# A change to a kernel

A Trainium2 kernel in raw Bass. Each change is traced through the code before it is run; then its result is given, and at the end why.

## The inputs

From the reference program:

~~~python
kernel_name = 'mk_seq_preln_d1_jaxref_r4_292138'
_drawn_inputs = setup_inputs
def setup_inputs(seed: int=0):
    np.random.seed(seed)
    _w = jnp.asarray
    def _L0_attn_setup():
        import jax, jax.numpy as jnp
        import numpy as np
        DIM = 256
        N_HEADS = 16
        HEAD_DIM = DIM // N_HEADS
        D_LATENT = 64
        B, T = (1, 1024)
        key = jax.random.key(seed)
        ks = jax.random.split(key, 6)
        s = 0.02
        return {'x': jax.random.normal(ks[0], (B, T, DIM), dtype=jnp.float32), 'W_DKV': jax.random.normal(ks[1], (DIM, D_LATENT), dtype=jnp.float32) * s, 'W_UK': jax.random.normal(ks[2], (D_LATENT, DIM), dtype=jnp.float32) * s, 'W_UV': jax.random.normal(ks[3], (D_LATENT, DIM), dtype=jnp.float32) * s, 'W_UQ': jax.random.normal(ks[4], (DIM, DIM), dtype=jnp.float32) * s, 'W_O': jax.random.normal(ks[5], (DIM, DIM), dtype=jnp.float32) * s}
    _L0_attn_in = _L0_attn_setup()
    def _L0_ffn_setup():
        import jax, jax.numpy as jnp
        import numpy as np
        D_MODEL = 256
        D_FF = 512
        NUM_EXPERTS = 8
        TOP_K = 2
        BATCH, SEQ = (2, 512)
        key = jax.random.key(seed)
        ks = jax.random.split(key, 5)
        s = 0.02
        x = jax.random.normal(ks[0], (BATCH, SEQ, D_MODEL), jnp.float32)
        Wr = jax.random.normal(ks[1], (D_MODEL, NUM_EXPERTS), jnp.float32) * s
        temp = jnp.ones((1,), jnp.float32)
        W1 = jax.random.normal(ks[2], (NUM_EXPERTS, D_MODEL, 2 * D_FF), jnp.float32) * s
        b1 = jnp.zeros((NUM_EXPERTS, 2 * D_FF), jnp.float32)
        W2 = jax.random.normal(ks[3], (NUM_EXPERTS, D_FF, D_MODEL), jnp.float32) * s
        b2 = jnp.zeros((NUM_EXPERTS, D_MODEL), jnp.float32)
        return {'x': x, 'Wr': Wr, 'temp': temp, 'W1': W1, 'b1': b1, 'W2': W2, 'b2': b2}
    _L0_ffn_in = _L0_ffn_setup()
    _d = {'L0_attn_x': _L0_attn_in['x'], 'L0_attn_W_DKV': _L0_attn_in['W_DKV'], 'L0_attn_W_UK': _L0_attn_in['W_UK'], 'L0_attn_W_UV': _L0_attn_in['W_UV'], 'L0_attn_W_UQ': _L0_attn_in['W_UQ'], 'L0_attn_W_O': _L0_attn_in['W_O'], 'L0_ffn_Wr': _L0_ffn_in['Wr'], 'L0_ffn_temp': _L0_ffn_in['temp'], 'L0_ffn_W1': _L0_ffn_in['W1'], 'L0_ffn_b1': _L0_ffn_in['b1'], 'L0_ffn_W2': _L0_ffn_in['W2'], 'L0_ffn_b2': _L0_ffn_in['b2']}
    _x0 = _d['L0_attn_x']
    _d['L0_attn_x'] = jax.random.normal(jax.random.fold_in(jax.random.key(seed), 1), (4, 1024, 256), dtype=_x0.dtype)
    del _x0
    return _d
def setup_inputs(seed=0):
    import zlib
    import numpy as np
    out = dict(_drawn_inputs(seed))
    spreads = {'L0_ffn_b1': (0.0, 0.8), 'L0_ffn_b2': (0.0, 0.8)}
    factors = {'L0_attn_W_DKV': 8.0,
     'L0_attn_W_UK': 8.0,
     'L0_attn_W_UV': 8.0,
     'L0_attn_W_UQ': 8.0,
     'L0_attn_W_O': 8.0,
     'L0_ffn_W1': 3.029,
     'L0_ffn_W2': 3.007}
    for name, (base, spread) in spreads.items():
        noise = np.random.default_rng([zlib.crc32(name.encode()), seed]).standard_normal(out[name].shape)
        drawn = base * np.exp(spread * noise) if base else spread * noise
        out[name] = jnp.asarray(drawn.astype(out[name].dtype))
    for name, factor in factors.items():
        out[name] = (out[name] * factor).astype(out[name].dtype)
    return out
~~~

## The kernel

This version passes the check below. Parts that the changes do not touch are left out, as marked.

~~~python
from contextlib import ExitStack
import concourse.bass as bass
from concourse import mybir
F32 = mybir.dt.float32
BF16 = mybir.dt.bfloat16
I32 = mybir.dt.int32
U32 = mybir.dt.uint32
ALU = mybir.AluOpType
ACT = mybir.ActivationFunctionType
AX = mybir.AxisListType
P = 128
BATCH, SEQ, D = 4, 1024, 256
NTOK = BATCH * SEQ
DC = D // P
LAT = 64
HEADS, HD = 16, 16
QUAD = 4
NQUAD = BATCH * HEADS // QUAD
CHUNK = 512
# ... lines 20 to 32 left out
def project_phase(nc, dram, x, w_dkv, w_uk, w_uv, w_uq):
    with ExitStack() as ctx:
        def sb(name, shape, dt=F32):
            return ctx.enter_context(nc.sbuf_tensor(name, shape, dt))
        def ps(name, shape, dt=F32):
            return ctx.enter_context(nc.psum_tensor(name, shape, dt))
        def sem(name):
            return ctx.enter_context(nc.semaphore(name))
        def pair(make, name, *rest):
            return [make(f"{name}{p}", *rest) for p in range(2)]
        ident = sb("a_ident", [P, P])
# ... lines 44 to 100 left out
        def _(pool):
            nc.gpsimd.memset(ident[:], 0.0).then_inc(ident0, 1)
# ... lines 103 to 111 left out
        def _(act):
            with act.Fori(0, NCHUNK // 2) as it:
                for p in range(2):
# ... lines 115 to 117 left out
                    nc.scalar.activation(xnT[:].rearrange("p c n -> p (c n)"), tv_ps[:],
                                         ACT.Copy).then_inc(xnT_ok, 1)
                    act.wait_ge(qk_ps_ok, it * 2 + p + 1)
                    act.wait_ge(part_out[p], (it + 1) * 32)
                    nc.scalar.activation(part[p][:, :, 0, :], qk_ps[:], ACT.Copy).then_inc(part1_ok, 1)
                    act.wait_ge(rest_ok, it * 2 + p + 2)
                    nc.scalar.activation(part[p][:, :, 1, :], rest[p][:], ACT.Copy).then_inc(part2_ok, 1)
                    act.wait_ge(part3_ok, it * 2 + p + 1)
                    for s, to in ((0, dram["q_parts"]), (1, dram["k_parts"])):
                        act.dma_start(to[:, :, :, bass.ds((it * 2 + p) * CHUNK, CHUNK)].rearrange(
                            "c g q n -> q c g n"), part[p][:, DC * s:DC * s + DC, :, :]).then_inc(part_out[p], 16)
# ... lines 129 to 135 left out
        def _(dve):
            for p in range(2):
                dve.sem_inc(x_free[p], 1)
                dve.sem_inc(part_out[p], 32)
                dve.sem_inc(v_st[p], 16)
            dve.sem_inc(rest_ok, 1)
            dve.sem_inc(v_ok, 1)
            with dve.Fori(0, NCHUNK // 2) as it:
                for p in range(2):
                    dve.wait_ge(x_ok[p], (it + 1) * 16)
                    dve.sem_inc(stats_turn, 1)
                    n = it * (2 * LN_STEPS) + p * LN_STEPS
                    for t in range(TPC):
                        last = nc.vector.bn_stats(stats[:, t, :], x_in[p][:, t, :])
                    last.then_inc(ln_chain, 1)
                    dve.wait_ge(ln_chain, n + 1)
                    dve.sem_inc(stats_turn, 1)
                    for t in range(TPC):
                        last = nc.vector.bn_aggr(mean_var[:, t, :], stats[:, t, :])
                    last.then_inc(ln_chain, 1)
                    dve.wait_ge(ln_chain, n + 2)
                    nc.vector.tensor_scalar(var_eps[:], mean_var[:, :, 1], EPS, None, ALU.add).then_inc(ln_chain, 1)
# ... lines 158 to 160 left out
                    nc.vector.tensor_tensor(newton[:], root[:], root[:], ALU.mult).then_inc(ln_chain, 1)
                    dve.wait_ge(ln_chain, n + 4)
                    nc.vector.tensor_tensor(newton[:], newton[:], var_eps[:], ALU.mult).then_inc(ln_chain, 1)
                    dve.wait_ge(ln_chain, n + 5)
                    nc.vector.tensor_scalar(newton[:], newton[:], -0.5, 1.5, ALU.mult, ALU.add).then_inc(ln_chain, 1)
                    dve.wait_ge(ln_chain, n + 6)
                    nc.vector.tensor_tensor(rstd[:], root[:], newton[:], ALU.mult).then_inc(ln_chain, 1)
                    dve.wait_ge(ln_chain, n + 7)
                    for t in range(TPC):
                        last = nc.vector.tensor_scalar(xn[p][:, t, :], x_in[p][:, t, :], mean_var[:, t, 0:1],
                                                       rstd[:, t:t + 1], ALU.subtract, ALU.mult)
                    last.then_inc(xn_ok[p], 1)
                    dve.wait_ge(xn_ok[p], it + 1)
                    dve.sem_inc(x_free[p], 1)
# ... lines 175 to 183 left out
        def _(pe):
            pe.wait_ge(ident_ok, 1)
            pe.wait_ge(w_in, 64)
            with pe.Fori(0, NCHUNK // 2) as it:
                for p in range(2):
                    pe.wait_ge(xn_ok[p], it + 1)
                    pe.wait_ge(v_ok, it * 2 + p + 1)
                    for c in range(DC):
                        for t in range(TPC):
                            last = nc.tensor.transpose(tv_ps[:, c * CHUNK + t * P:c * CHUNK + (t + 1) * P],
                                                       xn[p][:, t, c * P:(c + 1) * P], ident[:])
                    last.then_inc(xT_ps_ok, 1)
                    pe.wait_ge(xnT_ok, it * 2 + p + 1)
                    for c in range(DC):
                        last = nc.tensor.matmul(ckv_ps[0:LAT, :], wdkv[:, c, :], xnT[:, c, :], start=(c == 0),
                                                stop=(c == DC - 1))
                    last.then_inc(ckv_ps_ok, 1)
                    pe.wait_ge(rest_ok, it * 2 + p + 1)
                    for m in range(DC):
                        for c in range(DC):
                            nc.tensor.matmul(qk_ps[:, m, :], wuq[:, c, m * P:(m + 1) * P], xnT[:, c, :],
                                             start=(c == 0), stop=(c == DC - 1))
                    pe.wait_ge(ckvT_ok, it * 2 + p + 1)
                    for m in range(DC):
                        last = nc.tensor.matmul(qk_ps[:, DC + m, :], wuk[:, m * P:(m + 1) * P], ckvT[:],
                                                start=True, stop=True)
                    last.then_inc(qk_ps_ok, 1)
                    for t in range(TPC):
                        last = nc.tensor.matmul(tv_ps[:, t * D:(t + 1) * D], ckvT[:, t * P:(t + 1) * P], wuv[:],
                                                start=True, stop=True)
                    last.then_inc(v_ps_ok, 1)
HALF = 512
PER_HALF = HALF // P
UNITS = QT + PER_HALF
def prob_unit(u):
# ... lines 219 to 221 left out
    first = max(0, (j - PER_HALF) * P)
    return j, 1, first, HALF - first, j >= PER_HALF
# ... lines 224 to 231 left out
def attention_phase(nc, dram):
# ... lines 233 to 238 left out
    with ExitStack() as ctx:
        def sb(name, shape, dt=F32):
            return ctx.enter_context(nc.sbuf_tensor(name, shape, dt))
        def ps(name, shape, dt=F32):
            return ctx.enter_context(nc.psum_tensor(name, shape, dt))
        def sem(name):
            return ctx.enter_context(nc.semaphore(name))
        def several(make, n, name, *rest):
            return [make(f"{name}{p}", *rest) for p in range(n)]
        ident = sb("b_ident", [P, P], BF16)
# ... lines 249 to 275 left out
        rows_ok = sem("b_rows_ok")
# ... lines 277 to 285 left out
        def _(sp):
            def load(g):
                b, w = divmod(g, RING)
                if g >= RING:
                    sp.wait_ge(prob_sc_ok, PER_QUAD * (g - RING + 1))
                for stack, parts, order in ((q_st[w], dram["q_parts"], Q_PART), (k_st[w], dram["k_parts"], K_PART)):
                    c, first = divmod(w * QUAD * HD, P)
                    for row, g3 in enumerate(order):
                        sp.dma_start(stack[row * HD:(row + 1) * HD, :, :],
                                     parts[c, g3, first:first + QUAD * HD, b * SEQ:(b + 1) * SEQ].rearrange(
                                         "(h r) n -> r h n", h=QUAD)).then_inc(
                            stack_ok[w], 16)
                if g >= 2:
                    sp.wait_ge(v_aug_ok, g - 1)
                sp.dma_start(v_in[g % 2][:], dram["v"].rearrange("(b t p) d -> b p t d", b=BATCH, p=P)[
                    b, :, :, w * QUAD * HD:(w + 1) * QUAD * HD]).then_inc(v_in_ok[g % 2], 16)
            def store(g):
                sp.wait_ge(acc_out[1], g + 1)
                sp.dma_start(dram["ctx"][g], ctx_out[g % 2][:]).then_inc(ctx_st[g % 2], 16)
            load(0)
            for s in range(-2, NQUAD + 1):
                if s + 3 < NQUAD:
                    load(s + 3)
                if s >= 1:
                    store(s - 1)
                if 0 <= s + 1 < NQUAD:
                    g = s + 1
                    sp.wait_ge(rows_ok, g + 1)
# ... lines 314 to 319 left out
        def _(pool):
            for n, t in enumerate((ident, mask_max, mask_prob)):
                nc.gpsimd.memset(t[:], 0.0).then_inc(const0, 1)
            pool.wait_ge(const0, 3)
            nc.gpsimd.affine_select(out=ident[:], in_=ident[:], compare_op=ALU.not_equal, fill=1.0, base=0,
# ... lines 325 to 366 left out
        def _(act):
            def acc_copy(g, half):
# ... lines 369 to 371 left out
                nc.scalar.activation(ctx_out[g % 2][:, half * HALF:(half + 1) * HALF], acc_ps[half][:],
                                     ACT.Copy).then_inc(acc_out[half], 1)
            def rows_copy(g):
# ... lines 375 to 377 left out
                nc.scalar.activation(max_rows[g % 2][:], rows_ps[:], ACT.Copy).then_inc(rows_ok, 1)
# ... lines 379 to 400 left out
        def _(pe):
            def max_scores(g, u, h):
# ... lines 403 to 412 left out
                if diagonal:
                    mm = nc.tensor.matmul(out[:, width - P:width], ident[:], mask_max[:], start=False, stop=True)
                mm.then_inc(max_sc_ok, 1)
            def prob_scores(g, u, h):
                j, half, first, width, diagonal = prob_unit(u)
# ... lines 418 to 423 left out
                q0 = half * HALF + first
                mm = nc.tensor.matmul(out[:, 0:width], k_st[g % RING][0:MAXROWS, h, j * P:(j + 1) * P],
                                      q_st[g % RING][0:MAXROWS, h, q0:q0 + width], start=True, stop=not diagonal)
                if diagonal:
                    mm = nc.tensor.matmul(out[:, 0:P], ident[:], mask_prob[:], start=False, stop=True)
                mm.then_inc(prob_sc_ok, 1)
            def products(unit):
                g, u = divmod(unit, UNITS)
                j, half, first, width, _ = prob_unit(u)
# ... lines 433 to 437 left out
                for h in range(QUAD):
                    mm = nc.tensor.matmul(acc_ps[half][32 * h:32 * h + 2 * HD, first:first + width],
# ... lines 440 to 443 left out
            def max_rows_transposed(g):
                pe.wait_ge(max_part_ok, g + 1)
                if g >= 1:
                    pe.wait_ge(rows_ok, g)
                nc.tensor.transpose(rows_ps[:], max_part[:].rearrange("p a n -> p (a n)"), ident[:]).then_inc(
# ... lines 449 to 452 left out
                for u in range(UNITS):
                    if u == 3 and 0 <= s + 1 < NQUAD:
                        max_rows_transposed(s + 1)
                    for h in range(QUAD):
                        if s + 2 < NQUAD:
                            max_scores(s + 2, u, h)
                        if s >= 0:
                            prob_scores(s, u, h)
                    unit = s * UNITS + u - LAG
                    if unit >= 0:
                        products(unit)
            for unit in range(NQUAD * UNITS - LAG, NQUAD * UNITS):
                products(unit)
EXPERTS, TOP, FF = 8, 2, 512
FC = FF // P
BT = SEQ // P
# ... lines 469 to 476 stand in the diff
    with ExitStack() as ctx:
        def sb(name, shape, dt=F32):
            return ctx.enter_context(nc.sbuf_tensor(name, shape, dt))
        w_sb = (sb("m_w1", [P, EXPERTS, DC, 2 * FF]), sb("m_w2", [P, EXPERTS, FC, D]))
        tile_expert = sb("m_tile_expert", [1, SLOT_TILES + 1], I32)
        tile_row = sb("m_tile_row", [1, SLOT_TILES + 1], I32)
        w_in = ctx.enter_context(nc.semaphore("m_w_in"))
        route_phase(nc, dram, x, w_o, w_r, temp, w1, w2, w_sb, w_in, tile_expert, tile_row, out)
        expert_phase(nc, dram, w_sb, w_in, b1, b2, tile_expert, tile_row, out)
def route_phase(nc, dram, x, w_o, w_r, temp, w1, w2, w_sb, w_in, tile_expert, tile_row, out):
    BIG = 3.0e38
    QUADS = HEADS // QUAD
    with ExitStack() as ctx:
        def sb(name, shape, dt=F32):
            return ctx.enter_context(nc.sbuf_tensor(name, shape, dt))
        def ps(name, shape, dt=F32):
            return ctx.enter_context(nc.psum_tensor(name, shape, dt))
        def sem(name):
            return ctx.enter_context(nc.semaphore(name))
        def pair(make, name, *rest):
            return [make(f"{name}{p}", *rest) for p in range(2)]
        ident = sb("c_ident", [P, P])
        wo = sb("c_wo", [P, DC, D])
        wr = sb("c_wr", [P, DC, EXPERTS])
# ... lines 501 to 503 left out
        x_in = sb("c_x_in", [P, BT, D])
        inv_den = pair(sb, "c_inv_den", [P, HEADS])
        heads = pair(sb, "c_heads", [P, D])
        headsT = pair(sb, "c_headsT", [P, D])
        x2 = sb("c_x2", [P, BT, D])
# ... lines 509 to 515 left out
        slot_row = [pair(sb, f"c_slot_row{p}_", [P, BT, ROW]) for p in range(2)]
        xnT = pair(sb, "c_xnT", [P, DC, P])
        tokens = [P, BT, EXPERTS]
# ... lines 519 to 530 left out
        slot = pair(sb, "r_slot", [P, TOP, BT], I32)
        token_f = sb("r_token_f", [P, BT])
        chosen = sb("r_chosen", [P, EXPERTS, BT], BF16)
        before = sb("r_before", [P, P], BF16)
        ones = sb("r_ones", [P, P], BF16)
        ones_row = sb("r_ones_row", [P, EXPERTS * BT])
        running = sb("r_running", [P, EXPERTS, BT])
        place = sb("r_place", [P, EXPERTS, BT])
        count = sb("r_count", [P, EXPERTS])
        start = sb("r_start", [P, EXPERTS])
        base = sb("r_base", [P, EXPERTS])
        region = sb("r_region", [P, EXPERTS])
        pad_row = sb("r_pad_row", [P, SPARE, ROW])
        pad_slot_f = sb("r_pad_slot_f", [P, EXPERTS])
        pad_slot = sb("r_pad_slot", [P, EXPERTS], I32)
        partition = sb("r_partition", [P, 1])
        count_i = sb("r_count_i", [P, EXPERTS], I32)
        tiles_i = sb("r_tiles_i", [P, EXPERTS], I32)
        tiles = sb("r_tiles", [P, EXPERTS])
        tiles_end = sb("r_tiles_end", [P, EXPERTS])
        jump = sb("r_jump", [P, EXPERTS])
        tile_index = sb("r_tile_index", [P, SLOT_TILES + 1, EXPERTS])
        passed = sb("r_passed", [P, SLOT_TILES + 1, EXPERTS])
        tile_f = sb("r_tile_f", [P, SLOT_TILES + 1])
        rows_ps = pair(ps, "c_rows_ps", [P, QUADS, P])
        headsT_ps = pair(ps, "c_headsT_ps", [P, D])
        proj_ps = ps("c_proj_ps", [P, D])
        xnT_ps = pair(ps, "c_xnT_ps", [P, D])
        router_ps = ps("c_router_ps", [P, 3, EXPERTS * BT])
# ... lines 560 to 567 left out
        rows_ok = sem("c_rows_ok")
# ... lines 569 to 575 left out
        step = sem("c_step")
# ... lines 577 to 595 left out
        def _(sp):
# ... lines 597 to 599 left out
            for b in range(BATCH):
                if b:
                    sp.wait_ge(rows_ok, b * BT)
                sp.dma_start(ctx_in[:], dram["ctx"][b * QUADS:(b + 1) * QUADS, :, :].rearrange(
# ... lines 604 to 617 left out
            sp.dma_start(out[NTOK:OUT_ROWS, :], pad_row[:, 0, 0:D]).then_inc(spare_st, 16)
            sp.dma_start(dram["rows"][EXPERTS * REGION:EXPERTS * REGION + SPARE * P, :].rearrange(
# ... lines 620 to 623 left out
        def _(pool):
            nc.gpsimd.memset(ident[:], 0.0).then_inc(zeroed, 1)
# ... lines 626 to 628 left out
            nc.gpsimd.affine_select(out=ident[:], in_=ident[:], compare_op=ALU.not_equal, fill=1.0, base=0,
# ... lines 630 to 632 left out
            for tile, pattern, base0, by in ((order, [[0, BT], [-1, EXPERTS]], EXPERTS, 0),
                                             (token_f, [[P, BT]], 0, 1),
                                             (tile_index, [[1, SLOT_TILES + 1], [0, EXPERTS]], 0, 0),
                                             (region, [[REGION, EXPERTS]], 0, 0),
# ... lines 637 to 639 left out
            nc.gpsimd.iota(pad_row[:, :, ROW_ID:ROW].bitcast(I32), [[0, SPARE], [0, 1]], base=NTOK,
                           channel_multiplier=1).then_inc(pad_row_ok, 1)
            for b in range(BATCH):
                pool.wait_ge(slot_ok, b + 1)
                pool.wait_ge(copy_ok, b + 1)
                for t in range(BT):
                    for k in range(TOP):
                        nc.gpsimd.indirect_dma_start(
                            out=dram["rows"], out_offset=bass.IndirectOffsetOnAxis(ap=slot[b % 2][:, k, t:t + 1], axis=0),
                            in_=slot_row[b % 2][k][:, t, :], in_offset=None).then_inc(scattered[b % 2], 16)
            pool.wait_ge(pad_row_ok, 1)
            pool.wait_ge(pad_slot_ok, 1)
            for e in range(EXPERTS):
                nc.gpsimd.indirect_dma_start(
                    out=dram["rows"], out_offset=bass.IndirectOffsetOnAxis(ap=pad_slot[:, e:e + 1], axis=0),
                    in_=pad_row[:, 0, :], in_offset=None).then_inc(padded, 16)
            for p in range(2):
                pool.wait_ge(scattered[p], 16 * TOP * BT * BATCH // 2)
            pool.wait_ge(padded, 16 * EXPERTS)
        @block.vector
        def _(dve):
            done = [0]
            def then(ins):
                done[0] += 1
                ins.then_inc(step, 1)
                dve.wait_ge(step, done[0])
            def wide(ap, n=EXPERTS):
                return ap.unsqueeze(2).to_broadcast([P, ap.shape[1], n])
            def normalise(b, t):
                n = b * BT + t
                view = rows_ps[t % 2][:].rearrange("p g (h s r) -> p (g h) s r", h=QUAD, s=2)
                dve.wait_ge(rows_ok, n + 1)
                nc.vector.reciprocal(inv_den[t % 2][:], view[:, :, 1, 0]).then_inc(inv_den_ok, 1)
                dve.wait_ge(inv_den_ok, n + 1)
                nc.vector.tensor_tensor(heads[t % 2][:].rearrange("p (h r) -> p h r", r=HD), view[:, :, 0, :],
                                        inv_den[t % 2][:].unsqueeze(2).to_broadcast([P, HEADS, HD]),
                                        ALU.mult).then_inc(heads_ok, 1)
            def residual(b, t):
# ... lines 678 to 682 left out
                nc.vector.tensor_tensor(x2[:, t, :], proj_ps[:], x_in[:, t, :], ALU.add).then_inc(x2_ok, 1)
            def layer_norm(b):
                dve.wait_ge(x2_ok, (b + 1) * BT)
                for t in range(BT):
                    last = nc.vector.bn_stats(stats[:, t, :], x2[:, t, :])
                then(last)
                for t in range(BT):
                    last = nc.vector.bn_aggr(mean_var[:, t, :], stats[:, t, :])
                then(last)
                then(nc.vector.tensor_scalar(var_eps[:], mean_var[:, :, 1], EPS, None, ALU.add))
                nc.vector.reciprocal(inv_var[:], var_eps[:]).then_inc(inv_var_ok, 1)
                dve.wait_ge(root_ok, b + 1)
                then(nc.vector.tensor_tensor(newton[:], root[:], root[:], ALU.mult))
                then(nc.vector.tensor_tensor(newton[:], newton[:], var_eps[:], ALU.mult))
                then(nc.vector.tensor_scalar(newton[:], newton[:], -0.5, 1.5, ALU.mult, ALU.add))
                then(nc.vector.tensor_tensor(rstd[:], root[:], newton[:], ALU.mult))
                if b >= 2:
                    dve.wait_ge(scattered[b % 2], 16 * TOP * BT * (b // 2))
                for t in range(BT):
                    last = nc.vector.tensor_scalar(slot_row[b % 2][0][:, t, 0:D], x2[:, t, :], mean_var[:, t, 0:1],
                                                   rstd[:, t:t + 1], ALU.subtract, ALU.mult)
                last.then_inc(xn_ok, 1)
            def route(b):
                rows = slot_row[b % 2]
                dve.wait_ge(logit_ps_ok, b + 1)
                then(nc.vector.tensor_scalar(logits[:], logit_ps, inv_temp[:, 0:1], None, ALU.mult))
                values = logits
                for k in range(TOP):
                    then(nc.vector.tensor_reduce(top[k][:], values[:], AX.X, ALU.max))
                    then(nc.vector.tensor_tensor(rank[:], values[:], wide(top[k][:]), ALU.is_equal))
                    then(nc.vector.tensor_tensor(rank[:], rank[:], order[:], ALU.mult))
                    then(nc.vector.tensor_reduce(key[:], rank[:], AX.X, ALU.max))
                    then(nc.vector.tensor_tensor(one_hot[k][:], order[:], wide(key[:]), ALU.is_equal))
                    if k == 0:
                        then(nc.vector.tensor_scalar(second[:], one_hot[0][:], -2 * (BIG / 2), BIG / 2, ALU.mult,
                                                     ALU.add))
                        then(nc.vector.tensor_tensor(second[:], second[:], logits[:], ALU.min))
                        values = second
                nc.vector.tensor_tensor(chosen[:].rearrange("p e t -> p t e"), one_hot[0][:], one_hot[1][:],
                                        ALU.add).then_inc(chosen_ok, 1)
                nc.vector.tensor_tensor(gap[:], top[1][:], top[0][:], ALU.subtract).then_inc(gap_ok, 1)
                then(nc.vector.tensor_tensor(base[:], region[:], start[:], ALU.add))
                dve.wait_ge(power_ok, b + 1)
                then(nc.vector.tensor_scalar(total[:], power[:], 1.0, None, ALU.add))
                then(nc.vector.reciprocal(total[:], total[:]))
                nc.vector.tensor_copy(rows[0][:, :, ROW_W], total[:])
                nc.vector.tensor_tensor(rows[1][:, :, ROW_W], power[:], total[:], ALU.mult)
                for k in range(TOP):
                    nc.vector.tensor_copy(rows[k][:, :, ROW_ID].bitcast(I32), token_f[:])
                then(nc.vector.tensor_scalar(token_f[:], token_f[:], float(SEQ), None, ALU.add))
                dve.wait_ge(counts_ok, b + 1)
                then(nc.vector.tensor_tensor_scan(running[:].rearrange("p e t -> p (e t)"), ones_row[:],
                                                  router_ps[:, 2, :], 0.0, ALU.mult, ALU.add))
# ... lines 736 to 738 left out
                then(nc.vector.tensor_tensor(place[:], place[:], wide(base[:], BT), ALU.add))
                then(nc.vector.tensor_tensor(place[:], place[:], prefix_ps, ALU.add))
                then(nc.vector.tensor_tensor(start[:], start[:], count[:], ALU.add))
                for k in range(TOP):
                    then(nc.vector.tensor_tensor(picked[:], one_hot[k][:], place[:].rearrange("p e t -> p t e"),
                                                 ALU.mult))
                    then(nc.vector.tensor_reduce(slot_f[:], picked[:], AX.X, ALU.add))
                    then(nc.vector.tensor_copy(slot[b % 2][:, k, :], slot_f[:]))
                dve.sem_inc(slot_ok, 1)
            def tables():
                then(nc.vector.tensor_tensor(pad_slot_f[:], region[:], start[:], ALU.add))
                then(nc.vector.tensor_scalar(pad_slot_f[:], pad_slot_f[:], partition[:, 0:1], None, ALU.add))
                then(nc.vector.tensor_copy(pad_slot[:], pad_slot_f[:]))
                dve.sem_inc(pad_slot_ok, 1)
                then(nc.vector.tensor_scalar(count_i[:], start[:], float(P - 1), None, ALU.add))
# ... lines 754 to 756 left out
                then(nc.vector.tensor_tensor_scan(tiles_end[:], ones_row[:, 0:EXPERTS], tiles[:], 0.0, ALU.mult,
                                                  ALU.add))
                then(nc.vector.tensor_scalar(jump[:], tiles[:], -float(P), float(REGION), ALU.mult, ALU.add))
                then(nc.vector.tensor_tensor(passed[:], tile_index[:],
                                             tiles_end[:].unsqueeze(1).to_broadcast([P, SLOT_TILES + 1, EXPERTS]),
                                             ALU.is_ge))
                then(nc.vector.tensor_reduce(tile_f[:], passed[:], AX.X, ALU.add))
                then(nc.vector.tensor_scalar(tile_expert[:], tile_f[0:1, :], float(EXPERTS - 1), None, ALU.min))
                then(nc.vector.tensor_tensor(passed[:], passed[:],
                                             jump[:].unsqueeze(1).to_broadcast([P, SLOT_TILES + 1, EXPERTS]),
                                             ALU.mult))
                then(nc.vector.tensor_reduce(tile_f[:], passed[:], AX.X, ALU.add))
                then(nc.vector.scalar_tensor_tensor(out=tile_row[:], in0=tile_index[0:1, :, 0], scalar=float(P),
                                                    in1=tile_f[0:1, :], op0=ALU.mult, op1=ALU.add))
            nc.vector.memset(ones[:], 1.0)
# ... lines 772 to 788 left out
        def _(act):
            for b in range(BATCH + 1):
                for t in range(BT):
                    if b:
                        act.wait_ge(xnT_ps_ok, (b - 1) * BT + t + 1)
                        nc.scalar.activation(xnT[t % 2][:].rearrange("p c n -> p (c n)"), xnT_ps[t % 2][:],
                                             ACT.Copy).then_inc(xnT_ok, 1)
                    if b < BATCH:
                        act.wait_ge(headsT_ps_ok, b * BT + t + 1)
                        nc.scalar.activation(headsT[t % 2][:], headsT_ps[t % 2][:], ACT.Copy).then_inc(headsT_ok, 1)
                if b < BATCH:
# ... lines 800 to 802 left out
                    nc.scalar.activation(slot_row[b % 2][1][:, :, 0:D], slot_row[b % 2][0][:, :, 0:D],
                                         ACT.Copy).then_inc(copy_ok, 1)
# ... lines 805 to 808 left out
        def _(pe):
            def rows(b, t):
# ... lines 811 to 813 left out
                for g in range(QUADS):
                    last = nc.tensor.transpose(rows_ps[t % 2][:, g, :], ctx_in[:, g, t * P:(t + 1) * P], ident[:])
                last.then_inc(rows_ok, 1)
            def turned(b, t):
# ... lines 818 to 821 left out
                for c in range(DC):
                    last = nc.tensor.transpose(headsT_ps[t % 2][:, c * P:(c + 1) * P],
                                               heads[t % 2][:, c * P:(c + 1) * P], ident[:])
                last.then_inc(headsT_ps_ok, 1)
            def project(b, t):
# ... lines 827 to 830 left out
                for c in range(DC):
                    last = nc.tensor.matmul(proj_ps[:], headsT[t % 2][:, c * P:(c + 1) * P], wo[:, c, :],
                                            start=(c == 0), stop=(c == DC - 1))
                last.then_inc(proj_ok, 1)
            def normal_turned(b, t):
# ... lines 836 to 840 left out
                for c in range(DC):
                    last = nc.tensor.transpose(xnT_ps[t % 2][:, c * P:(c + 1) * P],
                                               slot_row[b % 2][0][:, t, c * P:(c + 1) * P], ident[:])
                last.then_inc(xnT_ps_ok, 1)
            def router(b, t):
# ... lines 846 to 848 left out
                for c in range(DC):
                    last = nc.tensor.matmul(logit_ps[:, t, :], xnT[t % 2][:, c, :], wr[:, c, :],
                                            start=(c == 0), stop=(c == DC - 1))
                if t == BT - 1:
                    last.then_inc(logit_ps_ok, 1)
            def counts(b):
# ... lines 855 to 857 left out
                nc.tensor.matmul(router_ps[:, 2, :], ones[:], flat, start=True,
# ... lines 859 to 861 left out
            for b in range(BATCH + 1):
                if b < BATCH:
                    pe.wait_ge(ctx_in_ok, 16 * (b + 1))
                for t in range(BT + 2):
                    if b < BATCH and t < BT:
                        rows(b, t)
                    if b and t < BT:
                        normal_turned(b - 1, t)
                    if b < BATCH and 1 <= t <= BT:
                        turned(b, t - 1)
                    if b and 1 <= t <= BT:
                        router(b - 1, t - 1)
                    if b < BATCH and t >= 2:
                        project(b, t - 2)
                if b:
                    counts(b - 1)
def expert_phase(nc, dram, w_sb, w_in, b1, b2, tile_expert, tile_row, out):
    with ExitStack() as ctx:
        def sb(name, shape, dt=F32):
            return ctx.enter_context(nc.sbuf_tensor(name, shape, dt))
        def ps(name, shape, dt=F32):
# ... lines 883 to 890 stand in the diff
        bias_in = [sb("e_b1_in", [P, H1 // P]), sb("e_b2_in", [P, H2 // P])]
        bias_rest = [sb("e_b1_rest", [P, H1 // P]), sb("e_b2_rest", [P, H2 // P])]
# ... lines 893 to 905 stand in the diff
        hiddenT_ps = ps("e_hiddenT_ps", [P, FF])
        y_ps = [ps(f"e_y_ps{n}", [P, D]) for n in range(2)]
        ident0 = sem("e_ident0")
        ident_ok = sem("e_ident_ok")
        bias_in_ok = sem("e_bias_in_ok")
# ... lines 911 to 917 stand in the diff
        a_ok = sem("e_a_ok")
        gate_ok = sem("e_gate_ok")
        hidden_ok = sem("e_hidden_ok")
        hiddenT_ps_ok = sem("e_hiddenT_ps_ok")
        hiddenT_ok = sem("e_hiddenT_ok")
        y_ps_ok = sem("e_y_ps_ok")
        token_ok = sem("e_token_ok")
        y_ok = sem("e_y_ok")
        turn = sem("e_turn")
# ... lines 927 to 970 stand in the diff
                whole, rest, part = bias_in[n], bias_rest[n], bias_part[n]
                nc.vector.tensor_copy(part[:, 0, :], whole[:]).then_inc(chain, 1)
                dve.wait_ge(chain, 5 * n + 1)
                nc.vector.tensor_tensor(rest[:], whole[:], part[:, 0, :], ALU.subtract).then_inc(chain, 1)
                dve.wait_ge(chain, 5 * n + 2)
                nc.vector.tensor_copy(part[:, 1, :], rest[:]).then_inc(chain, 1)
                dve.wait_ge(chain, 5 * n + 3)
# ... lines 978 to 1073 stand in the diff
        "k_parts": nc.dram_tensor("k_parts", [DC, PARTS, P, NTOK], BF16).ap(),
        "v": nc.dram_tensor("v_rows", [NTOK, D], F32).ap(),
        "ctx": nc.dram_tensor("ctx_cols", [NQUAD, P, SEQ], F32).ap(),
        "rows": nc.dram_tensor("slot_rows", [EXPERTS * REGION + SPARE * P, ROW], F32).ap(),
    }
    x = x.rearrange("b t d -> (b t) d")
    project_phase(nc, dram, x, w_dkv, w_uk, w_uv, w_uq)
    attention_phase(nc, dram)
    mixed_phase(nc, dram, x, w_o, w_r, temp, w1, b1, w2, b2, out)
_INS = ["L0_attn_x", "L0_attn_W_DKV", "L0_attn_W_UK", "L0_attn_W_UV", "L0_attn_W_UQ", "L0_attn_W_O", "L0_ffn_Wr",
        "L0_ffn_temp", "L0_ffn_W1", "L0_ffn_b1", "L0_ffn_W2", "L0_ffn_b2"]
def kernel(**inputs):
    import numpy as _np
    import concourse.bacc as _bacc
    from concourse.bass_utils import run_bass_kernel_spmd as _run
    nc = _bacc.Bacc("TRN2", target_bir_lowering=False, num_devices=1)
    arrays, args = {}, []
# ... lines 1091 to 1094 left out
    args.append(nc.dram_tensor("out_dram", (OUT_ROWS, D), F32, kind="ExternalOutput").ap())
    build(nc, *args)
    r = _run(nc, [arrays], core_ids=[0])
    return r.results[0]["out_dram"][:NTOK].reshape(BATCH, SEQ, D)
~~~

## The check

Each version is built for the chip and then run in the instruction-level simulator with its race detector on. The run must end, and the outputs must be finite and agree with the reference within bounds. A version can fail by a data race, a semaphore race, a deadlock, NaN or inf, wrong values, a read of memory that it has not written, or a refusal by the build. The simulator fills memory that was never written with NaN and refuses most reads of bytes that still belong to an earlier tile.

## Change 1, to the kernel above

~~~diff
--- before.py
+++ after.py
@@ -469,8 +469,10 @@
 REGION = NTOK + P
 ROW_W, ROW_ID, ROW = D, D + 1, D + 2
 SLOT_TILES = (TOP * NTOK + EXPERTS * (P - 1)) // P
-SLOT_UNROLL = 4
-SLOT_TILES += -SLOT_TILES % SLOT_UNROLL
+ROW_BUFS = 5
+SLOT_UNROLL = 2 * ROW_BUFS
+SLOT_LEAD = 2
+SLOT_TILES += -(SLOT_TILES - SLOT_LEAD) % SLOT_UNROLL
 SPARE = SLOT_TILES + 1 - TOP * NTOK // P
 OUT_ROWS = NTOK + P
 def mixed_phase(nc, dram, x, w_o, w_r, temp, w1, b1, w2, b2, out):
@@ -883,8 +885,8 @@
             return ctx.enter_context(nc.psum_tensor(name, shape, dt))
         def sem(name):
             return ctx.enter_context(nc.semaphore(name))
-        U = SLOT_UNROLL
-        LOOPS = SLOT_TILES // U
+        U, B = SLOT_UNROLL, ROW_BUFS
+        LOOPS = (SLOT_TILES - SLOT_LEAD) // U
         H1, H2 = 2 * FF * EXPERTS, D * EXPERTS
         w1_sb, w2_sb = w_sb
         ident = sb("e_ident", [P, P])
@@ -893,13 +895,13 @@
         bias_part = [sb("e_b1_part", [P, PARTS, H1 // P], BF16), sb("e_b2_part", [P, PARTS, H2 // P], BF16)]
         bias = [sb("e_b1", [PARTS, EXPERTS, 2 * FF], BF16), sb("e_b2", [PARTS, EXPERTS, D], BF16)]
         ones = sb("e_ones", [PARTS, P], BF16)
-        rows = [sb(f"e_rows{n}", [P, ROW]) for n in range(U)]
+        rows = [sb(f"e_rows{n}", [P, ROW]) for n in range(B)]
         rowsT = [sb(f"e_rowsT{n}", [P, D]) for n in range(2)]
         gate = [sb(f"e_gate{n}", [P, FF]) for n in range(2)]
         hidden = [sb(f"e_hidden{n}", [P, FF]) for n in range(2)]
         hiddenT = [sb(f"e_hiddenT{n}", [P, FF]) for n in range(2)]
-        token = [sb(f"e_token{n}", [P, 1], I32) for n in range(U)]
-        y = [sb(f"e_y{n}", [P, D]) for n in range(U)]
+        token = [sb(f"e_token{n}", [P, 1], I32) for n in range(B)]
+        y = [sb(f"e_y{n}", [P, D]) for n in range(B)]
         rowsT_ps = ps("e_rowsT_ps", [P, D])
         a_ps = [ps(f"e_a_ps{n}", [P, FF]) for n in range(2)]
         g_ps = [ps(f"e_g_ps{n}", [P, FF]) for n in range(2)]
@@ -911,7 +913,7 @@
         chain = sem("e_chain")
         bias_ok = sem("e_bias_ok")
         ones_ok = sem("e_ones_ok")
-        rows_ok = [sem(f"e_rows_ok{n}") for n in range(U)]
+        rows_ok = [sem(f"e_rows_ok{n}") for n in range(B)]
         rowsT_ps_ok = sem("e_rowsT_ps_ok")
         rowsT_ok = sem("e_rowsT_ok")
         g_ok = sem("e_g_ok")
@@ -927,44 +929,60 @@
         added = sem("e_added")
         landed = sem("e_landed")
         block = ctx.enter_context(nc.Block())
+        def steps(eng, step):
+            for n in range(SLOT_LEAD):
+                step(n, n, n)
+            with eng.Fori(0, LOOPS) as it:
+                for t in range(SLOT_LEAD, SLOT_LEAD + U):
+                    step(it * U + t, t, None)
+            for n in range(SLOT_TILES, SLOT_TILES + 2):
+                step(n, n, n)
+        def cycle(n, c, back=0):
+            if isinstance(n, int):
+                return (n - back) // B
+            return (n - c) // B + (c - back) // B
         @block.sync
         def _(sp):
-            def load(n, t, by_value):
-                row = sp.value_load(tile_row[0:1, n:n + 1] if by_value else tile_row[0:1, bass.ds(n, 1)],
+            def load(n, c):
+                row = sp.value_load(tile_row[0:1, n:n + 1] if isinstance(n, int) else tile_row[0:1, bass.ds(n, 1)],
                                     min_val=0, max_val=EXPERTS * REGION + (SPARE - 1) * P)
-                sp.dma_start(rows[t][:], dram["rows"][bass.ds(row, P), :]).then_inc(rows_ok[t], 16)
+                sp.dma_start(rows[c % B][:], dram["rows"][bass.ds(row, P), :]).then_inc(rows_ok[c % B], 16)
             sp.dma_start(bias_in[0][:], b1.rearrange("e (q n) -> (e q) n", n=H1 // P)).then_inc(bias_in_ok, 16)
             sp.dma_start(bias_in[1][:], b2.rearrange("e (q n) -> (e q) n", n=H2 // P)).then_inc(bias_in_ok, 16)
-            load(0, 0, True)
+            for n in range(SLOT_LEAD + 1):
+                load(n, n)
             sp.wait_ge(chain, 2 * 5)
             for n in range(2):
                 for q in range(PARTS):
                     sp.dma_start(bias[n][q:q + 1, :, :].rearrange("o e n -> o (e n)").rearrange(
                         "o (p n) -> o p n", p=P), bias_part[n][:, q, :]).then_inc(bias_ok, 16)
             with sp.Fori(0, LOOPS) as it:
-                for t in range(1, U + 1):
-                    sp.wait_ge(y_ok, it * U + t + 1)
-                    load(it * U + t, t % U, False)
+                for c in range(SLOT_LEAD, SLOT_LEAD + U):
+                    sp.wait_ge(y_ok, it * U + c + 2)
+                    load(it * U + c + 1, c + 1)
         @block.gpsimd
         def _(pool):
-            pool.sem_inc(landed, U)
+            pool.sem_inc(landed, B)
             nc.gpsimd.memset(ident[:], 0.0).then_inc(ident0, 1)
             pool.wait_ge(ident0, 1)
             nc.gpsimd.affine_select(out=ident[:], in_=ident[:], compare_op=ALU.not_equal, fill=1.0, base=0,
                                     pattern=[[-1, P]], channel_multiplier=1).then_inc(ident_ok, 1)
+            def add(n, c):
+                pool.wait_ge(y_ok, n + 1 + B)
+                pool.sem_inc(turn, 1)
+                nc.gpsimd.indirect_dma_start(
+                    out=out, out_offset=bass.IndirectOffsetOnAxis(ap=token[c % B][:], axis=0), in_=y[c % B][:],
+                    in_offset=None, compute_op=ALU.add).then_inc(added, 16)
+                pool.wait_ge(added, (n + 1) * 16)
+                pool.sem_inc(landed, 1)
+            for n in range(SLOT_LEAD):
+                add(n, n)
             with pool.Fori(0, LOOPS) as it:
-                for t in range(U):
-                    pool.wait_ge(y_ok, it * U + t + 1 + U)
-                    pool.sem_inc(turn, 1)
-                    nc.gpsimd.indirect_dma_start(
-                        out=out, out_offset=bass.IndirectOffsetOnAxis(ap=token[t][:], axis=0), in_=y[t][:],
-                        in_offset=None, compute_op=ALU.add).then_inc(added, 16)
-                    pool.wait_ge(added, (it * U + t + 1) * 16)
-                    pool.sem_inc(landed, 1)
-            pool.wait_ge(added, SLOT_TILES * 16)
+                for c in range(SLOT_LEAD, SLOT_LEAD + U):
+                    add(it * U + c, c)
         @block.vector
         def _(dve):
-            dve.sem_inc(y_ok, U)
+            dve.sem_inc(y_ok, B)
             nc.vector.memset(ones[:], 1.0).then_inc(ones_ok, 1)
             dve.wait_ge(bias_in_ok, 32)
             for n in range(2):
@@ -978,96 +996,97 @@
                 nc.vector.tensor_tensor(rest[:], rest[:], part[:, 1, :], ALU.subtract).then_inc(chain, 1)
                 dve.wait_ge(chain, 5 * n + 4)
                 nc.vector.tensor_copy(part[:, 2, :], rest[:]).then_inc(chain, 1)
-            def rows_turned(n, p):
+            def rows_turned(n, c):
                 dve.wait_ge(rowsT_ps_ok, n + 1)
-                nc.vector.tensor_copy(rowsT[p][:], rowsT_ps[:]).then_inc(rowsT_ok, 1)
+                nc.vector.tensor_copy(rowsT[c % 2][:], rowsT_ps[:]).then_inc(rowsT_ok, 1)
+            def gated(n, c):
+                dve.wait_ge(a_ok, n + 1)
+                dve.wait_ge(gate_ok, n + 1)
+                nc.vector.tensor_tensor(hidden[c % 2][:], a_ps[c % 2][:], gate[c % 2][:],
+                                        ALU.mult).then_inc(hidden_ok, 1)
+            def weighted(n, c):
+                dve.wait_ge(landed, n + 1)
+                dve.wait_ge(y_ps_ok, n + 1)
+                nc.vector.tensor_copy(token[c % B][:], rows[c % B][:, ROW_ID:ROW].bitcast(I32)).then_inc(token_ok, 1)
+                nc.vector.tensor_scalar(y[c % B][:], y_ps[c % 2][:], rows[c % B][:, ROW_W:ROW_W + 1], None,
+                                        ALU.mult).then_inc(y_ok, 1)
+            def step(n, c, value):
+                if value is None or n + 1 < SLOT_TILES:
+                    rows_turned(n + 1, c + 1)
+                if value is None or n < SLOT_TILES:
+                    gated(n, c)
+                if value is None or n >= 2:
+                    weighted(n - 2, c - 2)
             rows_turned(0, 0)
-            with dve.Fori(0, LOOPS) as it:
-                def gated(t):
-                    dve.wait_ge(a_ok, it * U + t + 1)
-                    dve.wait_ge(gate_ok, it * U + t + 1)
-                    nc.vector.tensor_tensor(hidden[t % 2][:], a_ps[t % 2][:], gate[t % 2][:],
-                                            ALU.mult).then_inc(hidden_ok, 1)
-                def weighted(t):
-                    dve.wait_ge(landed, it * U + t + 1)
-                    dve.wait_ge(y_ps_ok, it * U + t + 1)
-                    nc.vector.tensor_copy(token[t][:], rows[t][:, ROW_ID:ROW].bitcast(I32)).then_inc(token_ok, 1)
-                    nc.vector.tensor_scalar(y[t][:], y_ps[t % 2][:], rows[t][:, ROW_W:ROW_W + 1], None,
-                                            ALU.mult).then_inc(y_ok, 1)
-                for t in range(U + 2):
-                    if t < U:
-                        rows_turned(it * U + t + 1, (t + 1) % 2)
-                        gated(t)
-                    if t >= 2:
-                        weighted(t - 2)
+            steps(dve, step)
         @block.scalar
         def _(act):
-            with act.Fori(0, LOOPS) as it:
-                def silu(t):
-                    act.wait_ge(g_ok, it * U + t + 1)
-                    nc.scalar.activation(gate[t % 2][:], g_ps[t % 2][:], ACT.Silu).then_inc(gate_ok, 1)
-                def hidden_turned(t):
-                    act.wait_ge(hiddenT_ps_ok, it * U + t + 1)
-                    nc.scalar.activation(hiddenT[t % 2][:], hiddenT_ps[:], ACT.Copy).then_inc(hiddenT_ok, 1)
-                for t in range(U + 1):
-                    if t < U:
-                        silu(t)
-                    if t >= 1:
-                        hidden_turned(t - 1)
+            def silu(n, c):
+                act.wait_ge(g_ok, n + 1)
+                nc.scalar.activation(gate[c % 2][:], g_ps[c % 2][:], ACT.Silu).then_inc(gate_ok, 1)
+            def hidden_turned(n, c):
+                act.wait_ge(hiddenT_ps_ok, n + 1)
+                nc.scalar.activation(hiddenT[c % 2][:], hiddenT_ps[:], ACT.Copy).then_inc(hiddenT_ok, 1)
+            def step(n, c, value):
+                if value is None or n < SLOT_TILES:
+                    silu(n, c)
+                if value is None or 1 <= n <= SLOT_TILES:
+                    hidden_turned(n - 1, c - 1)
+            steps(act, step)
         @block.tensor
         def _(pe):
-            def rows_turned(n, t):
-                for c in range(DC):
-                    last = nc.tensor.transpose(rowsT_ps[:, c * P:(c + 1) * P], rows[t][:, c * P:(c + 1) * P], ident[:])
+            def rows_turned(n, c):
+                pe.wait_ge(rows_ok[c % B], (cycle(n, c) + 1) * 16)
+                if not isinstance(n, int) or n >= 1:
+                    pe.wait_ge(rowsT_ok, n)
+                for d in range(DC):
+                    last = nc.tensor.transpose(rowsT_ps[:, d * P:(d + 1) * P], rows[c % B][:, d * P:(d + 1) * P],
+                                               ident[:])
                 last.then_inc(rowsT_ps_ok, 1)
+            def expert_of(n):
+                return pe.value_load(tile_expert[0:1, n:n + 1] if isinstance(n, int) else tile_expert[0:1, bass.ds(n, 1)],
+                                     min_val=0, max_val=EXPERTS - 1)
+            def up(n, c, expert):
+                pe.wait_ge(rowsT_ok, n + 1)
+                for out_ps, first, done in ((g_ps[c % 2], FF, g_ok), (a_ps[c % 2], 0, a_ok)):
+                    nc.tensor.matmul(out_ps[:], ones[:], bias[0][:, bass.ds(expert, 1), first:first + FF].rearrange(
+                        "p e n -> p (e n)"), start=True, stop=False)
+                    for d in range(DC):
+                        last = nc.tensor.matmul(out_ps[:], rowsT[c % 2][:, d * P:(d + 1) * P],
+                                                w1_sb[:, bass.ds(expert, 1), d, first:first + FF].rearrange(
+                                                    "p e n -> p (e n)"), start=False, stop=(d == DC - 1))
+                    last.then_inc(done, 1)
+            def hidden_turned(n, c):
+                pe.wait_ge(hidden_ok, n + 1)
+                for f in range(FC):
+                    last = nc.tensor.transpose(hiddenT_ps[:, f * P:(f + 1) * P], hidden[c % 2][:, f * P:(f + 1) * P],
+                                               ident[:])
+                last.then_inc(hiddenT_ps_ok, 1)
+            def down(n, c, expert):
+                pe.wait_ge(y_ok, n - 1 + B)
+                nc.tensor.matmul(y_ps[c % 2][:], ones[:], bias[1][:, bass.ds(expert, 1), :].rearrange(
+                    "p e n -> p (e n)"), start=True, stop=False)
+                pe.wait_ge(hiddenT_ok, n + 1)
+                for f in range(FC):
+                    last = nc.tensor.matmul(y_ps[c % 2][:], hiddenT[c % 2][:, f * P:(f + 1) * P],
+                                            w2_sb[:, bass.ds(expert, 1), f, :].rearrange("p e n -> p (e n)"),
+                                            start=False, stop=(f == FC - 1))
+                last.then_inc(y_ps_ok, 1)
+            def step(n, c, value):
+                if value is None or n + 1 < SLOT_TILES:
+                    rows_turned(n + 1, c + 1)
+                if value is None or n < SLOT_TILES:
+                    up(n, c, expert_of(n))
+                if value is None or n >= 2:
+                    down(n - 2, c - 2, expert_of(n - 2))
+                if value is None or 1 <= n <= SLOT_TILES:
+                    hidden_turned(n - 1, c - 1)
             pe.wait_ge(ident_ok, 1)
-            pe.wait_ge(rows_ok[0], 16)
             rows_turned(0, 0)
             pe.wait_ge(ones_ok, 1)
             pe.wait_ge(w_in, 32 * EXPERTS)
             pe.wait_ge(bias_ok, 16 * 2 * PARTS)
-            with pe.Fori(0, LOOPS) as it:
-                expert = [pe.value_load(tile_expert[0:1, bass.ds(it * U + t, 1)], min_val=0, max_val=EXPERTS - 1)
-                          for t in range(U)]
-                def up(t):
-                    pe.wait_ge(rowsT_ok, it * U + t + 1)
-                    for out_ps, first, done in ((g_ps[t % 2], FF, g_ok), (a_ps[t % 2], 0, a_ok)):
-                        nc.tensor.matmul(out_ps[:], ones[:], bias[0][:, bass.ds(expert[t], 1), first:first + FF].rearrange(
-                            "p e n -> p (e n)"), start=True, stop=False)
-                        for c in range(DC):
-                            last = nc.tensor.matmul(out_ps[:], rowsT[t % 2][:, c * P:(c + 1) * P],
-                                                    w1_sb[:, bass.ds(expert[t], 1), c, first:first + FF].rearrange(
-                                                        "p e n -> p (e n)"), start=False, stop=(c == DC - 1))
-                        last.then_inc(done, 1)
-                def hidden_turned(t):
-                    pe.wait_ge(hidden_ok, it * U + t + 1)
-                    for c in range(FC):
-                        last = nc.tensor.transpose(hiddenT_ps[:, c * P:(c + 1) * P], hidden[t % 2][:, c * P:(c + 1) * P],
-                                                   ident[:])
-                    last.then_inc(hiddenT_ps_ok, 1)
-                def down(t):
-                    pe.wait_ge(y_ok, it * U + t - 1 + U)
-                    nc.tensor.matmul(y_ps[t % 2][:], ones[:], bias[1][:, bass.ds(expert[t], 1), :].rearrange(
-                        "p e n -> p (e n)"), start=True, stop=False)
-                    pe.wait_ge(hiddenT_ok, it * U + t + 1)
-                    for c in range(FC):
-                        last = nc.tensor.matmul(y_ps[t % 2][:], hiddenT[t % 2][:, c * P:(c + 1) * P],
-                                                w2_sb[:, bass.ds(expert[t], 1), c, :].rearrange("p e n -> p (e n)"),
-                                                start=False, stop=(c == FC - 1))
-                    last.then_inc(y_ps_ok, 1)
-                for t in range(U + 2):
-                    if t < U:
-                        if t < U - 1:
-                            pe.wait_ge(rows_ok[t + 1], (it + 1) * 16)
-                        else:
-                            pe.wait_ge(rows_ok[0], (it + 2) * 16)
-                        pe.wait_ge(rowsT_ok, it * U + t + 1)
-                        rows_turned(it * U + t + 1, (t + 1) % U)
-                        up(t)
-                    if t >= 2:
-                        down(t - 2)
-                    if 1 <= t <= U:
-                        hidden_turned(t - 1)
+            steps(pe, step)
 def build(nc, x, w_dkv, w_uk, w_uv, w_uq, w_o, w_r, temp, w1, b1, w2, b2, out):
     dram = {
         "q_parts": nc.dram_tensor("q_parts", [DC, PARTS, P, NTOK], BF16).ap(),
~~~

### Trace

1. The hunks in order.
   - Constants: `SLOT_UNROLL` becomes 10, with `ROW_BUFS = 5` and `SLOT_LEAD = 2`; the rounding of `SLOT_TILES` changes.
   - `LOOPS`: now counts `SLOT_TILES - SLOT_LEAD`.
   - Buffers: `rows`, `token`, `y` and `rows_ok` go from 4 to 5.
   - `steps` and `cycle` are new helpers.
   - sync: three loads come ahead, then the loop loads tile n+1.
   - gpsimd: `add` with two leading calls; the final wait on `added` goes.
   - vector, scalar, tensor: loops that drained every 4 tiles become one continuous pipeline with lead and tail; the PE loads expert numbers per use.

2. Constants. (2·4096 + 8·127)//128 = 71. The old rounding gave 72. The new one adds -(69) % 10 = 1, also 72. `LOOPS` = 70/10 = 7 and `SPARE` = 73 - 64 = 9, as before. The route tables and DRAM shapes therefore keep their sizes.

3. `steps` runs n = 0, 1, then it = 0..6 with t = 2..11, giving n = 2..71, then 72 and 73. Since n - c = 10·it, both c % 5 and c % 2 equal n's residues. Slots are consistent across the loop edges.

4. Are all tiles covered once? On DVE, `rows_turned(0)` comes first, the lead turns 1 and 2, the loop turns 3..72, and the tail none. `gated` covers 0..71. `weighted(n - 2)` covers 0..69 in the loop and 70, 71 in the tail. The PE has `up` 0..71, `down` 0..71 and `hidden_turned` 0..71 (0 at n = 1, 71 at n = 72). ACT has `silu` 0..71 and `hidden_turned` 0..71. Producer and consumer counts match.

5. Row loads. `load(0..2)` go to slots 0..2 without a wait, which are free. The loop loads m = n+1 = 3..72 after `wait_ge(y_ok, it * U + c + 2)`, that is m+1. With `y_ok` starting at 5, m = 3 and 4 need 4 and 5 and go at once. m = 5 needs 6, so `weighted(0)` has ended and slot 0 is free. m = 72 needs 73, meaning 68 outputs, so tile 67 in slot 2 is finished. PE transposes of that tile precede its `down`, whose completion `weighted` awaited. The index 72 is inside `tile_row`'s 73 entries.

6. Does the PE wait for the right load? `cycle` yields 2·it + c//5, plus 1, times 16. Tile 5 comes from step n = 4 with it = 0, c = 5: 32, the second load of slot 0. Tile 12 (it = 0, c = 12) needs 48, the third of slot 2; tile 13 (it = 1, c = 3) needs (2+0+1)·16 = 48, the third of slot 3. Tile 72 (it = 6, c = 12) needs (12+2+1)·16 = 240; slot 2 received tiles 2, 7, ..., 72, fifteen loads. Two loads never share a slot semaphore in flight, because the later one waits for `weighted` of the earlier. The warning in the Trainium skill's "DMA: Bandwidth & Descriptors" about DMAs sharing a semaphore does not bite. The `//` is applied to a loop expression; how the builder lowers it is not printed, and its value is exact.

7. `rowsT_ps` and `rowsT`. PE `rows_turned(m)` waits `rowsT_ok >= m`, so the copy of m-1 is done before the overwrite. DVE writes `rowsT[m % 2]` after the transpose of m, which follows `up(m-2)` on the PE; matmuls complete in program order per the Trainium skill's "TensorE: Matmul & The Clock Gate". The reader is finished.

8. `g_ps`, `a_ps`, `gate`, `hidden`. Before `up(n)` the PE ran `hidden_turned(n-2)` in step n-1, waiting `hidden_ok >= n-1`; thus `gated(n-2)` and the `silu(n-2)` it awaited are done, and both PSUM banks are free. `gated(n)` waits `a_ok`, behind the transpose that read `hidden[n % 2]`. `silu(n)` waits `g_ok`, which depends on DVE's `rows_turned(n)`, queued after `gated(n-2)`. The same holds at n = 12, across the loop edge.

9. `hiddenT_ps` is single. `hidden_turned(m)` runs at step m+1 after `down(m-1)`, which waited `hiddenT_ok >= m`; ACT's copy of m-1 has ended. In the tail, `down(70)` precedes `hidden_turned(71)`. ACT's write of `hiddenT[m % 2]` follows the PE's `down(m-2)`, queued before that transpose. Ordered.

10. `y_ps`. `down(m)` waits `y_ok >= m-1+5`, so `weighted(m-2)` has read the buffer. m = 0 and 1 need 4 and 5, met initially. m = 71 needs 75, or 70 outputs. Overlap of `down(m+1)` with `weighted(m)` touches the other `y_ps` tensor; the wait spacing is the earlier one and the PSUM allocation is unchanged.

11. `token` and `y`. `weighted(m)` waits `landed >= m+1`; from 5, tile 5 needs `add(0)` complete. `add(m)` waits `y_ok >= m+6`; the last needs 77 = 5 + 72. Does the missing final wait leave a DMA unfinished? Each `add` itself waits `added >= (n+1)*16`, the last 1152, so no. `weighted` reads rows after `y_ps_ok`, itself behind the PE's wait for that load.

12. Circular waits? At step n DVE's `weighted(n-2)` needs PE `down(n-2)` of step n, which needs ACT's copy from step n-1 and `weighted(n-4)`. PE `rows_turned(n+1)` needs a load gated by `weighted(n-4)`, at DVE step n-2. PE `hidden_turned(n-1)` needs `gated(n-1)`, before it in DVE order. `landed` for n-2 needs `add(n-7)`. All edges point backwards.

13. Expert reads: `expert_of(n)` and `expert_of(n-2)` stay within 0..71 and load the scalar immediately before use. Twenty short-lived loads per loop trip replace four held ones; register reuse is not printed. `tile_expert` was written in the earlier phase, whose end is unchanged.

14. Space: the growth is 1032 + 4 + 1024 = 2060 bytes per partition. Weights take 98304, and the rest of this phase about 48 KB, far below the usable 208 KiB. One more semaphore is added. Operands keep their engines and memories.

15. No fault follows from the printed lines. The riskiest new access is the reload of `rows[c % B]` with the pipeline no longer drained. It is closed by `sp.wait_ge(y_ok, it * U + c + 2)`, with the matching `rows_ok` count from `cycle`. What remains open is the builder's treatment of `//` and of more registers. The forecast is a pass.

Verdict before the run: it passes the check (chance of passing: 88 in 100).

### Result

The version passed the check.

## Why change 1 passed

A near version deadlocked:

~~~text
DeadlockException: Deadlock detected!
simulate(): machine quiescent with 8 timeline(s) still parked — deadlock:
  The program has branches, so an instruction said to be still to come may never run.
  Core 0: PE is stuck at I-13731 (EventSemaphore, just before kernel.py:1043): e_rows_ok2 (Sem196) is 224 and must be >= 240. Everything found on this core that adds to it has run; SP I-12065 (DMACopy, kernel.py:949) is the last in program order.
  Core 0: ACT is stuck at I-12545 (Activation, kernel.py:1026): e_g_ok (Sem201) is 71 and must be >= 72. PE I-12737 (Matmult, kernel.py:1055) adds 1 on each pass of its loop, and PE is stuck in that loop at I-13731; 9 more instructions would add to it.
[cut]
~~~

From that version to this one:

~~~diff
--- before.py
+++ after.py
@@ -950,6 +950,6 @@
             sp.dma_start(bias_in[0][:], b1.rearrange("e (q n) -> (e q) n", n=H1 // P)).then_inc(bias_in_ok, 16)
             sp.dma_start(bias_in[1][:], b2.rearrange("e (q n) -> (e q) n", n=H2 // P)).then_inc(bias_in_ok, 16)
-            load(0, 0)
-            load(1, 1)
+            for n in range(SLOT_LEAD + 1):
+                load(n, n)
             sp.wait_ge(chain, 2 * 5)
             for n in range(2):
@@ -959,6 +959,6 @@
             with sp.Fori(0, LOOPS) as it:
                 for c in range(SLOT_LEAD, SLOT_LEAD + U):
-                    sp.wait_ge(y_ok, it * U + c + 1)
-                    load(it * U + c, c)
+                    sp.wait_ge(y_ok, it * U + c + 2)
+                    load(it * U + c + 1, c + 1)
         @block.gpsimd
         def _(pool):
~~~

The easiest break was the load count. In the last loop step, n = 71, `rows_turned(n + 1, c + 1)` runs for tile 72, although nothing multiplies that tile. It waits for `(cycle(n, c) + 1) * 16` = (12 + 2 + 1)·16 = 240 on slot 2. The sync queue must issue 73 loads, tiles 0 to 72. `for n in range(SLOT_LEAD + 1)` issues three and `load(it * U + c + 1, c + 1)` issues 70. Slot 2 receives tiles 2, 7, ..., 72: fifteen loads, 240.

The near version issued `load(0, 0)`, `load(1, 1)` and 70 loads of `load(it * U + c, c)`, tiles 0 to 71. Slot 2 then got fourteen loads, 224. The message reports exactly that: `e_rows_ok2 (Sem196) is 224 and must be >= 240`, with every increment found already run. The PE stops before `up(71)`, so `e_g_ok` stays at 71 while ACT needs 72.

The deciding rule comes from the code and the message: a wait is met only if enough increments are issued for it. The shifted load stays safe through `wait_ge(y_ok, it * U + c + 2)`: load m needs m + 1, and since `y_ok` starts at 5, tile m - 5 has already left the slot.

The trace in hindsight. The forecast was right. Step 5 decided it, by counting loads 3 to 72 inside the loop, together with step 6, which set the need of tile 72 at 240 against fifteen loads. Steps 7 to 11 close the reuse of the other shared buffers and the removed final wait. Step 6 rested on the unprinted lowering of `//`, and step 13 on unprinted register reuse and on the earlier phase's end. The pass settles that this program builds and runs in the simulator with them. A chip run was not run.

To carry over. When a drained loop becomes a pipeline with lead and tail steps, count the loads issued per slot and compare them with the last prefetching wait, including one for a tile that is never computed. Then check the reuse wait of each shifted load.
